# A change to a kernel

A Trainium2 kernel in Tile. Each change is traced through the code before it is run; then its result is given, and at the end why.

## The inputs

From the reference program:

~~~python
kernel_name = 'mk_cond_resid_d2_seqx_r8_66e575'
~~~

The reference program's inputs, by name, type and shape:

~~~text
x: float32 [8, 128, 512]
itok_B_0_15: int32 [8]
itok_Bx16_0_63: int32 [8, 16]
itok_B_207_1644: int32 [8]
L0_cond_weight: float32 [16, 512, 512]
L1_cond_Wq: float32 [4096, 512]
L1_cond_Wk: float32 [1024, 512]
L1_cond_Wv: float32 [1024, 512]
L1_cond_Wo: float32 [512, 4096]
L1_cond_q_norm_w: float32 [128]
L1_cond_k_norm_w: float32 [128]
L1_cond_k_cache: float32 [64, 32, 8, 128]
L1_cond_v_cache: float32 [64, 32, 8, 128]
~~~

## The kernel

This version passes the check below. Parts that the changes do not touch are left out, as marked.

~~~python
import math
from contextlib import ExitStack
import numpy as np
import concourse.bass as bass
import concourse.tile as tile
from concourse import mybir
from concourse.masks import make_identity
from concourse._compat import with_exitstack
FP = mybir.dt.float32
I32 = mybir.dt.int32
AF = mybir.ActivationFunctionType
ALU = mybir.AluOpType
AX = mybir.AxisListType
PSUM = bass.MemoryType.PSUM
P = 128
B = 8
S = 128
HID = 512
KC = HID // P
D = 128
HQ, HK = 32, 8
REP = HQ // HK
PAGES, PSIZE, NPP = 64, 32, 16
L = NPP * PSIZE
LC = L // P
LA = L + S
Q4 = P // 4
NC = LA // P
QK = LA // 4
NADAPT = 16
G = 4
GK = HK // G
GQ = HQ // G
THETA = 10000.0
EPS = 1e-6
SCALE = 1.0 / float(np.sqrt(D))
FAR = 1e30
# ... lines 38 to 40 left out
ROUND = 1.5 * 2**23
PI_BELOW = 3.1415925
# ... lines 43 to 61 left out
):
    nc = tc.nc
    H2 = D // 2
    GW = GK * D
    def pool(name, bufs=1, **kw):
        return ctx.enter_context(tc.tile_pool(name=name, bufs=bufs, **kw))
# ... lines 68 to 70 left out
    facing = pool("facing", 2)
    lora = pool("lora")
    cache = pool("cache")
    values_p = pool("values", 2)
    news = pool("news", 3)
    work = pool("work")
    probs = pool("probs", 3)
    turned = pool("turned", 2)
    pts = pool("pts")
    small = pool("small", 2)
    xch = pool("xch", 3, space=bass.MemoryType.DRAM)
    ps_sc = pool("ps_sc", 2, space=PSUM)
    ps_mm = pool("ps_mm", 4, space=PSUM)
    ctx.enter_context(tc.manual_schedule())
    ids_i = const.tile([P, B], I32, name="ids_i")
    nc.sync.dma_start(out=ids_i, in_=adapter_ids.partition_broadcast(P))
    acc = [const.tile([P, HID], FP, name=f"acc_{b}") for b in range(B)]
    x1T = [const.tile([P, KC, S], FP, name=f"x1T_{b}") for b in range(B)]
    def load_x(b, eng=None):
        (eng or nc.sync).dma_start(out=acc[b], in_=x[b])
    load_x(0, nc.scalar)
    len_i = const.tile([P, B], I32, name="len_i")
    nc.scalar.dma_start(out=len_i, in_=seqlens.partition_broadcast(P))
    ivf = const.tile([P, H2], FP, name="ivf")
    nc.scalar.dma_start(out=ivf, in_=inv_freq.partition_broadcast(P))
    def weight_rows(kind, g, n, m=1):
        if kind == "kv":
            src = wk if n < 2 else wv
            lo = g * GW + (n % 2) * P
            return src[lo : lo + m * P, :]
        if kind in ("q0", "q1"):
            lo = (g * GQ + 4 * int(kind[1])) * D + n * P
            return wq[lo : lo + m * P, :]
        half = int(kind[1])
        lo = (g * GQ + 4 * half) * D
        return wo[n * P : (n + m) * P, lo : lo + 4 * D]
    raw = {}
    first = {}
    for kind, pl, tag in (("kv", turned, "tp"), ("lora", turned, "tp"), ("q0", pts, "pT")):
        t = pl.tile([P, 4, REP, QK], FP, tag=tag, name=f"raw_{kind}")
        first[kind] = t.rearrange("p a r k -> p (a r k)")[:, 0 : 4 * HID]
    t = wts.tile([P, 4, 4, 4, Q4], FP, tag="o1", name="raw_q1")
    first["q1"] = t.rearrange("p n b c j -> p (n b c j)")
    def load_first(kind, n, m, eng):
        eng.dma_start(
            out=first[kind][:, n * 512 : (n + m) * 512].rearrange("p (n i) -> p n i", n=m),
            in_=weight_rows(kind, 0, n, m).rearrange("(n p) i -> p n i", p=P),
        )
        for k in range(n, n + m):
            raw[kind, 0, k] = first[kind][:, k * 512 : (k + 1) * 512]
    load_first("kv", 0, 2, nc.sync)
    load_first("kv", 2, 2, nc.scalar)
    bt_i = work.tile([P, 4, S], I32, tag="oT0", name="bt_i")
    bt_i = bt_i.rearrange("p a s -> p (a s)")[:, 0 : 4 * B * LC].rearrange("p (c q) -> p c q", q=4)
    nc.scalar.dma_start(
        out=bt_i.rearrange("p c q -> p (c q)"),
        in_=block_table.rearrange("b n -> (b n)").partition_broadcast(P),
    )
    wn = const.tile([P, 2, D], FP, name="wn")
    nc.scalar.dma_start(out=wn[:, 0, :], in_=q_norm_w.partition_broadcast(P))
    nc.scalar.dma_start(out=wn[:, 1, :], in_=k_norm_w.partition_broadcast(P))
    par = const.tile([P, 1], I32, name="par")
    nc.gpsimd.iota(par, pattern=[[0, 1]], base=0, channel_multiplier=1)
    ident = const.tile([P, P], FP, name="ident")
    make_identity(nc, ident)
    inner = const.tile([P, 1], FP, name="inner")
    quad = const.tile([P, 1], FP, name="quad")
    for a in range(4):
        rows = slice(Q4 * a, Q4 * a + Q4)
        nc.gpsimd.iota(
            inner[rows, :],
            pattern=[[0, 1]],
            base=0,
            channel_multiplier=1,
            allow_small_or_imprecise_dtypes=True,
        )
        nc.gpsimd.memset(quad[rows, :], float(a))
    key_no = const.tile([P, 4, LC, Q4], FP, name="key_no")
    nc.gpsimd.iota(
        key_no,
        pattern=[[1, 4], [P, LC], [4, Q4]],
        base=0,
        channel_multiplier=0,
        allow_small_or_imprecise_dtypes=True,
    )
    mhalf = const.tile([P, GQ + GK], FP, name="mhalf")
    nc.gpsimd.memset(mhalf, -0.5)
    masks = [const.tile([P, 4, NC, Q4], FP, name=f"mask_{n}") for n in range(2)]
    for m in masks:
        nc.gpsimd.memset(m[:, :, LC, :], 0.0)
    lora_ix = const.tile([P, B], I32, name="lora_ix")
    nc.vector.scalar_tensor_tensor(
        out=lora_ix,
        in0=ids_i,
        scalar=float(HID // 4),
        in1=par.to_broadcast([P, B]),
        op0=ALU.mult,
        op1=ALU.add,
    )
    lora_rows = lora_w.rearrange("m (p j) i -> (m p) (j i)", j=4)
    lraw = {}
    def gather_lora(b, dst=None):
        if dst is None:
            dst = lora.tile([P, 4, REP, QK], FP, tag="raw", name=f"lraw_{b}")
            dst = dst.rearrange("p a r k -> p (a r k)")[:, 0 : 4 * HID]
        lraw[b] = dst
        nc.gpsimd.indirect_dma_start(
            out=dst,
            out_offset=None,
            in_=lora_rows,
            in_offset=bass.IndirectOffsetOnAxis(ap=lora_ix[:, b : b + 1], axis=0),
        )
    steps = [(g, b) for g in range(G) for b in range(B)]
    last = len(steps) - 1
    TR = 0.11
    turns_at = {}
    def at(i, s, early, f, n=4):
        turns_at.setdefault((i + s // 8, s % 8), []).append((early, n * TR, f))
    for i, (g, b) in enumerate(steps):
        if i == 0:
            at(i, 1, True, lambda: turn_x1(1))
            at(i, 3, False, lambda: turn_q(0, 1))
            at(i, 7, False, lambda: turn_q(1, 0))
            for n, h in enumerate((5, 6, 6, 7)):
                at(i, h, False, lambda n=n: turn_weights(("o0", 0, n)))
            for n, h in enumerate((7, 8, 9, 10)):
                at(i, h, False, lambda n=n: turn_weights(("o1", 0, n)))
        if i == last:
            at(i - 1, 6, False, lambda: turn_q(last, 0))
            at(i, 2, True, lambda: turn_q(last, 1))
        at(i, 2, True, lambda i=i: turn_k(i, 1), 1)
        if i < last:
            at(i, 6 if i else 7, False, lambda i=i: turn_k(i + 1, 0), 1)
        if g == 0 and b + 2 < B:
            at(i, 0, True, lambda b=b: turn_x(b + 2))
            for c in range(KC):
                at(i, c if i else c + 2, False, lambda b=b, c=c: turn_lora(b + 2, c))
            at(i, 8, True, lambda b=b: turn_x1(b + 2))
    for turns in turns_at.values():
        turns.sort(key=lambda t: not t[0])
    turns_of, turn_when, reads_at = [], {}, {}
    def read_at(slot, key):
        reads_at.setdefault(slot, []).append(key)
    for g in range(1, G):
        before = 8 * B * (g - 1)
        for k, kind in enumerate(("kv", "q0", "q1")):
            for n in range(4):
                turn_when[before + 9 + 3 * (4 * k + n)] = len(turns_of)
                turns_of.append((kind, g, n))
                h = (2, 3, 5)[k]
                read_at(before + 8 * (B - 2) + h + n, (kind, g, n))
        for k, kind in enumerate(("o0", "o1")):
            for n in range(4):
                turn_when[before + 46 + 3 * (4 * k + n)] = len(turns_of)
                turns_of.append((kind, g, n))
                read_at(8 * (B * g + 1) + k + n, (kind, g, n))
    loaded = [0]
    def load_next(eng=nc.scalar):
        if loaded[0] < len(turns_of):
            key = turns_of[loaded[0]]
            loaded[0] += 1
            t = stage.tile([P, 512], FP, tag="st", name="st_{}_{}_{}".format(*key))
            eng.dma_start(out=t, in_=weight_rows(*key))
            raw[key] = t
    gather_lora(0, first["lora"])
    load_first("q0", 0, 4, nc.gpsimd)
    gather_lora(1)
    def more_loads():
        nc.vector.memset(first["q1"][:, 0:1], 0.0)
        load_first("q1", 0, 4, nc.sync)
        load_x(1)
        load_x(2)
        for k in range(2):
            for n in range(4):
                t = (acc, x1T)[k][B - 4 + n]
                raw[f"o{k}", 0, n] = t if k == 0 else t.rearrange("p c s -> p (c s)")
                nc.sync.dma_start(out=raw[f"o{k}", 0, n], in_=weight_rows(f"o{k}", 0, n))
    val_ix = const.tile([P, G, B * LC], I32, name="val_ix")
    key_ix = const.tile([P, G, B * LC], I32, name="key_ix")
    def row_numbers():
        sel = const.tile([P, 3], FP, name="sel")
        for k in range(3):
            nc.vector.tensor_scalar(sel[:, k : k + 1], inner, 8.0 * (k + 1), None, ALU.is_ge)
        sk = const.tile([P, 1], FP, name="sk")
        nc.vector.scalar_tensor_tensor(
            out=sk, in0=inner, scalar=4.0, in1=quad, op0=ALU.mult, op1=ALU.add
        )
        for k in range(3):
            nc.vector.scalar_tensor_tensor(
                out=sk, in0=sel[:, k : k + 1], scalar=-32.0, in1=sk, op0=ALU.mult, op1=ALU.add
            )
        nc.vector.tensor_scalar(sk, sk, float(G), None, ALU.mult)
        sv = const.tile([P, 1], FP, name="sv")
        nc.vector.tensor_scalar(sv, inner, float(G), None, ALU.mult)
        temp = work.tile([P, GK, D], FP, tag="k", name="pages").rearrange("p h d -> p (h d)")
        bt_f = temp[:, 0 : 4 * B * LC].rearrange("p (c q) -> p c q", q=4)
        page = temp[:, 4 * B * LC : 5 * B * LC]
        step = temp[:, 5 * B * LC : 6 * B * LC]
        nc.vector.tensor_copy(bt_f, bt_i)
        nc.vector.tensor_copy(page, bt_f[:, :, 0])
        for k in range(3):
            nc.vector.tensor_tensor(step, bt_f[:, :, k + 1], bt_f[:, :, k], ALU.subtract)
            nc.vector.scalar_tensor_tensor(
                out=page, in0=step, scalar=sel[:, k : k + 1], in1=page, op0=ALU.mult, op1=ALU.add
            )
        nc.vector.scalar_tensor_tensor(
            out=key_ix[:, 0, :],
            in0=page,
            scalar=float(PSIZE * G),
            in1=sk.to_broadcast([P, B * LC]),
            op0=ALU.mult,
            op1=ALU.add,
        )
        for r in range(4):
            rows = slice(32 * r, 32 * r + 32)
            nc.vector.scalar_tensor_tensor(
                out=val_ix[rows, 0, :],
                in0=bt_f[rows, :, r],
                scalar=float(PSIZE * G),
                in1=sv[rows, :].to_broadcast([32, B * LC]),
                op0=ALU.mult,
                op1=ALU.add,
            )
        for g in range(1, G):
            nc.vector.tensor_scalar(key_ix[:, g, :], key_ix[:, 0, :], float(g), None, ALU.add)
            nc.vector.tensor_scalar(val_ix[:, g, :], val_ix[:, 0, :], float(g), None, ALU.add)
    CW = const.tile([P, 2, B, D], FP, name="CW")
    SW = const.tile([P, 2, B, D], FP, name="SW")
    len_f = const.tile([P, B], FP, name="len_f")
    rope = {}
    def table_set(func):
        nc.scalar.activation(rope["one"], rope["one"], func)
    rope["one"] = const.tile([P, 1], FP, name="one")
    nc.gpsimd.memset(rope["one"], 0.0)
    def rope_angles():
        nc.vector.tensor_copy(len_f, len_i)
        par_f = const.tile([P, 1], FP, name="par_f")
        nc.vector.tensor_copy(par_f, par)
        pos = const.tile([P, B], FP, name="pos")
        nc.vector.tensor_scalar(pos, len_f, par_f, None, ALU.add)
        def temp(tag):
            t = work.tile([P, 4, D], FP, tag=tag, name=f"rope_{tag}")
            return t.rearrange("p h (u d) -> p (h u) d", u=2)
        ang, turns, sin, cos = temp("q0"), temp("q1"), temp("tq0"), temp("sw")
        nc.vector.tensor_tensor(
            ang,
            pos.unsqueeze(2).to_broadcast([P, B, H2]),
            ivf.unsqueeze(1).to_broadcast([P, B, H2]),
            ALU.mult,
        )
        nc.vector.tensor_scalar(turns, ang, 1.0 / (2 * math.pi), ROUND, ALU.mult, ALU.add)
        nc.vector.tensor_scalar(turns, turns, ROUND, None, ALU.subtract)
        for part in (TWO_PI_1, TWO_PI_2, TWO_PI_3):
            nc.vector.scalar_tensor_tensor(
                out=ang, in0=turns, scalar=-part, in1=ang, op0=ALU.mult, op1=ALU.add
            )
        nc.vector.tensor_scalar(ang, ang, PI_BELOW, -PI_BELOW, ALU.min, ALU.max)
        nc.scalar.activation(sin, ang, AF.Sin)
        nc.scalar.activation(cos, ang, AF.Abs)
        rope["sin"], rope["cos"] = sin, cos
    def rope_cos():
        cos = rope["cos"]
        nc.vector.tensor_scalar(cos, cos, -1.0, math.pi / 2, ALU.mult, ALU.add)
        nc.scalar.activation(cos, cos, AF.Sin)
        table_set(AF.Exp)
    def rope_table(n):
        sin, cos = rope["sin"], rope["cos"]
        if n == 0:
            nc.vector.tensor_scalar(wn[:, 0, :], wn[:, 0, :], -SCALE, None, ALU.mult)
        w1 = wn[:, n, 0:H2].unsqueeze(1).to_broadcast([P, B, H2])
        w2 = wn[:, n, H2:D].unsqueeze(1).to_broadcast([P, B, H2])
        nc.vector.tensor_tensor(SW[:, n, :, H2:D], sin, w1, ALU.mult)
        nc.vector.scalar_tensor_tensor(
            out=SW[:, n, :, 0:H2], in0=sin, scalar=-1.0, in1=w2, op0=ALU.mult, op1=ALU.mult
        )
        nc.vector.tensor_tensor(CW[:, n, :, 0:H2], cos, w1, ALU.mult)
        nc.vector.tensor_tensor(CW[:, n, :, H2:D], cos, w2, ALU.mult)
    pending, later, to_write = [], [], []
    UNIT = 0.86
    def transposed(name, blocks, dsts, copy=None, spare=False):
        if spare:
            t = ps_sc.tile([P, 1024], FP, tag="sc", name=name)[:, 0:HID]
        else:
            t = ps_mm.tile([P, HID], FP, tag="mm", name=name)
        t = t.rearrange("p (c n) -> p c n", c=4)
        for j, blk in enumerate(blocks):
            nc.tensor.transpose(t[:, j, :], blk, ident)
        for dst, lo, n in dsts:
            (copy or nc.scalar.copy)(dst, t[:, lo : lo + n, :])
    def chunks(ap):
        return [ap[:, c * P : (c + 1) * P] for c in range(KC)]
    wT = {}
    def turn_weights(key, copy=nc.scalar.copy):
        kind, a, n = key
        if n == 0:
            wT[kind] = wts.tile([P, 4, 4, 4, Q4], FP, tag=kind, name=f"w_{kind}_{a}")
        t = ps_mm.tile([P, HID], FP, tag="mm", name="wt_{}_{}_{}".format(*key))
        rows = raw.pop(key)
        for c in range(KC):
            nc.tensor.transpose(t[:, c * P : (c + 1) * P], rows[:, c * P : (c + 1) * P], ident)
        copy(
            wT[kind][:, n, :, :, :].rearrange("p b c j -> p c b j"),
            t.rearrange("p (c b j) -> p c b j", c=4, b=4),
        )
    def weights_of(kind, c):
        return wT[kind].rearrange("p n b c j -> p (n b) c j")[:, :, c, :]
    w_dram = {}
    def send_weights(kind, a, n):
        t = facing.tile([P, 4, 4, Q4], FP, tag="tw", name=f"tw_{kind}_{a}_{n}")
        nc.vector.transpose(t, raw.pop((kind, a, n)).rearrange("p (c i a) -> p a c i", c=4, a=4))
        if n == 0:
            w_dram[kind, a] = xch.tile([4, 4, P, 4 * Q4], FP, tag=f"xw_{kind}", name=f"xw_{kind}_{a}")
        return lambda: nc.scalar.dma_start(
            out=w_dram[kind, a][n].rearrange("b (i a) x -> (b i) (a x)", a=4),
            in_=t.rearrange("p a c j -> p (a c j)"),
        )
    def receive_weights(kind, a, n):
        if n == 0:
            wT[kind] = wts.tile([P, 4, 4, 4, Q4], FP, tag=kind, name=f"w_{kind}_{a}")
        nc.scalar.dma_start(
            out=wT[kind][:, n, :, :, :].rearrange("p b c j -> p b (c j)"),
            in_=w_dram[kind, a][n].rearrange("b p x -> p b x"),
        )
    def turn_lora(b, c, copy=None, spare=False):
        if c == 0:
            wT["lora"] = lora.tile([P, KC, 4, P], FP, tag="wT", name=f"wT_{b}")
        rows = lraw[b].rearrange("p (j i) -> p j i", j=4)
        transposed(
            f"lw_{b}_{c}",
            [rows[:, j, c * P : (c + 1) * P] for j in range(4)],
            [(wT["lora"][:, c, :, :], 0, 4)],
            copy,
            spare,
        )
    def turn_x(b, copy=None):
        transposed(f"x_{b}", chunks(acc[b]), [(x1T[b], 0, 4)], copy)
    def turn_x1(b, copy=None):
        transposed(f"x1_{b}", chunks(acc[b]), [(x1T[b], 0, 4)], copy)
    def group(name, pieces, after):
        y = [None]
        def piece(k, operands):
            if k == 0:
                if len(pending) > 1:
                    run(pending)
                y[0] = ps_mm.tile([P, HID], FP, tag="mm", name=name)
            lhsT, rhs = operands()
            nc.tensor.matmul(y[0], lhsT=lhsT, rhs=rhs, start=(k == 0), stop=(k == len(pieces) - 1))
            if k == len(pieces) - 1:
                after(y[0])
        return [(UNIT, lambda k=k, o=o: piece(k, o)) for k, o in enumerate(pieces)]
    def add_to_acc(b, store=False):
        def after(y):
            def add():
                nc.vector.tensor_tensor(acc[b], y, acc[b], ALU.add)
                if store:
                    nc.sync.dma_start(out=out[b], in_=acc[b])
            pending.append(add)
        return after
    def lora_y(b):
        def after(y):
            def add():
                a = acc[b].rearrange("s (p j) -> s j p", j=4)
                nc.vector.tensor_tensor(a, y.rearrange("s (j p) -> s j p", j=4), a, ALU.add)
            pending.append(add)
        return group(
            f"y_{b}",
            [
                lambda c=c: (x1T[b][:, c, :], wT["lora"][:, c, :, :].rearrange("k j p -> k (j p)"))
                for c in range(KC)
            ],
            after,
        )
    k_rows = k_cache.rearrange("n s (g h) d -> (n s g) (h d)", g=G)
    v_rows = v_cache.rearrange("n s (g h) d -> (n s g) (h d)", g=G)
    class Step:
        def __init__(self):
            self.kT, self.qT, self.q, self.pT, self.oT = {}, {}, {}, {}, {}
            self.scaled = set()
    st = [Step() for _ in steps]
    def gather(i, dst, src, rows, c):
        g, b = steps[i]
        at = b * LC + c
        nc.gpsimd.indirect_dma_start(
            out=dst[:, c, :],
            out_offset=None,
            in_=src,
            in_offset=bass.IndirectOffsetOnAxis(ap=rows[:, g, at : at + 1], axis=0),
        )
    def gather_k(i, c):
        s = st[i]
        if c == 0:
            s.kc = cache.tile([P, LC, GW], FP, tag="kc", name=f"kc_{i}")
        gather(i, s.kc, k_rows, key_ix, c)
    def gather_v(i, c):
        s = st[i]
        if c == 0:
            s.vc = values_p.tile([P, LC, GW], FP, tag="vc", name=f"vc_{i}")
        gather(i, s.vc, v_rows, val_ix, c)
    def make_mask(i):
        b = steps[i][1]
        nc.vector.tensor_scalar(
            masks[i % 2][:, :, 0:LC, :], key_no, len_f[:, b : b + 1], FAR, ALU.is_ge, ALU.mult
        )
    by_pe = {(0, 0), (0, 1), (1, 0), (last, 0), (last, 1)}
    def rotate(i, y, dst, ss, table, n, between=None):
# ... lines 476 to 478 left out
        sq = work.tile([P, D], FP, tag="sq", name=f"sq_{i}_{table}")
# ... lines 480 to 483 left out
        sw = work.tile([P, 4, D], FP, tag="sw", name=f"sw_{i}_{table}")
# ... lines 485 to 488 left out
        elif turned_order:
            cw = work.tile([P, 4, D], FP, tag=f"tq{n}", name=f"cw_{i}_{n}")
# ... lines 491 to 511 left out
    def norm_scales(i, n, width):
        s = st[i]
        ss = s.ss[n]
        rs = small.tile([P, 6], FP, tag=f"rs{n}", name=f"rs_{i}_{n}")
        nc.gpsimd.tensor_scalar(ss[:, 0:width], ss[:, 0:width], EPS, 1.0, ALU.add, ALU.mult)
        nc.gpsimd.tensor_tensor(rs[:, 0:width], ss[:, 0:width], mhalf[:, 0:width], ALU.pow)
        def rest():
            for h in range(4):
                q = s.q[n][:, h, :]
                nc.scalar.activation(q, q, AF.Identity, scale=rs[:, h : h + 1])
            if n == 0:
                for j in range(GK):
                    nc.vector.tensor_scalar(
                        s.k[:, j, :], s.k[:, j, :], rs[:, 4 + j : 5 + j], None, ALU.mult
                    )
            s.scaled.add(n)
            if (i, n) not in by_pe:
                later.append(lambda: send_q(i, n))
        pending.append(rest)
    def project(i, what):
        g, b = steps[i]
        s = st[i]
        def after_kv(y):
            s.k = work.tile([P, GK, D], FP, tag="k", name=f"k_{i}")
            s.vn = news.tile([P, GW], FP, tag="vn", name=f"vn_{i}")
            s.ss = [
                small.tile([P, 6], FP, tag=f"ss{n}", name=f"ss_{i}_{n}") for n in range(2)
            ]
            def rest():
                nc.scalar.copy(s.vn, y[:, GW : 2 * GW])
                rotate(i, y, s.k, s.ss[0][:, 4:6], 1, 0)
            pending.append(rest)
        def after_q(n):
            def after(y):
                s.q[n] = work.tile([P, 4, D], FP, tag=f"q{n}", name=f"q_{i}_{n}")
                def rest():
                    rotate(
                        i,
                        y,
                        s.q[n],
                        s.ss[n][:, 0:4],
                        0,
                        n,
                        lambda: norm_scales(i, n, 6 if n == 0 else 4),
                    )
                pending.append(rest)
            return after
        after = after_kv if what == "kv" else after_q(int(what[1]))
        return group(
            f"pj_{i}_{what}",
            [lambda c=c: (x1T[b][:, c, :], weights_of(what, c)) for c in range(KC)],
            after,
        )
    def turn_kc(i, j, copy=None):
        s = st[i]
        s.kT[j] = work.tile([P, 4, NC, Q4], FP, tag=f"kT{j}", name=f"kT_{i}_{j}")
        t = ps_mm.tile([P, HID], FP, tag="mm", name=f"kct_{i}_{j}")
        t = t.rearrange("d (c a i) -> d c a i", c=LC, a=4)
        for c in range(LC):
            nc.tensor.transpose(
                t[:, c, :, :].rearrange("d a i -> d (a i)"), s.kc[:, c, j * D : (j + 1) * D], ident
            )
        (copy or nc.scalar.copy)(s.kT[j][:, :, 0:LC, :].rearrange("d a c i -> d c a i"), t)
    def turn_k(i, j, copy=None):
        s = st[i]
        t = ps_mm.tile([P, HID], FP, tag="mm", name=f"kt_{i}_{j}")
        t = t[:, 0:P].rearrange("d (i a) -> d i a", a=4)
        nc.tensor.transpose(t.rearrange("d i a -> d (i a)"), s.k[:, j, :], ident)
        (copy or nc.scalar.copy)(s.kT[j][:, :, LC, :].rearrange("d a i -> d i a"), t)
    def turn_q(i, n, copy=None):
        s = st[i]
        assert n in s.scaled
        s.qT[n] = work.tile([P, 4, 4, Q4], FP, tag=f"qT{n}", name=f"qT_{i}_{n}")
        t = ps_mm.tile([P, HID], FP, tag="mm", name=f"qt_{i}_{n}")
        for h in range(4):
            nc.tensor.transpose(t[:, h * S : (h + 1) * S], s.q[n][:, h, :], ident)
        (copy or nc.scalar.copy)(
            s.qT[n].rearrange("d b h q -> d h b q"), t.rearrange("d (h b q) -> d h b q", h=4, b=4)
        )
    to_read = []
    def send_k(i):
        s = st[i]
        tk = work.tile([P, 4, GK, LC * Q4], FP, tag="tk", name=f"tk_{i}")
# ... lines 595 to 599 left out
        s.xk = xch.tile([4, P, GK, LC * Q4], FP, tag="xk", name=f"xk_{i}")
# ... lines 601 to 604 left out
    def receive_k(i, j):
        s = st[i]
        s.kT[j] = work.tile([P, 4, NC, Q4], FP, tag=f"kT{j}", name=f"kT_{i}_{j}")
        nc.sync.dma_start(
            out=s.kT[j][:, :, 0:LC, :].rearrange("d b c k -> d b (c k)"),
            in_=s.xk[:, :, j, :].rearrange("b d x -> d b x"),
        )
    def send_q(i, n):
        s = st[i]
        tq = work.tile([P, 4, 4, Q4], FP, tag=f"tq{n}", name=f"tq_{i}_{n}")
        nc.vector.transpose(tq, s.q[n].rearrange("p h (a d) -> p a h d", a=4))
        xq = xch.tile([4, P, 4, Q4], FP, tag=f"xq{n}", name=f"xq_{i}_{n}")
        nc.sync.dma_start(
            out=xq.rearrange("b (i a) h q -> (b i) (a h q)", a=4),
            in_=tq.rearrange("p a h q -> p (a h q)"),
        )
        def receive():
            s.qT[n] = work.tile([P, 4, 4, Q4], FP, tag=f"qT{n}", name=f"qT_{i}_{n}")
            nc.sync.dma_start(
                out=s.qT[n].rearrange("d b h q -> d b (h q)"),
                in_=xq.rearrange("b d h q -> d b (h q)"),
            )
        to_read.append((now[0], receive))
    now = [0]
    def values(i, j):
        s = st[i]
        def operands(c):
            pT = s.pT[j].rearrange("p b r (c q) -> p c (b r) q", c=NC)
            v = s.vc[:, c, :] if c < LC else s.vn
            return v[:, j * D : (j + 1) * D], pT[:, c, :, :]
        def after(o):
            s.oT[j] = work.tile([P, REP, S], FP, tag=f"oT{j}", name=f"oT_{i}_{j}")
            pending.append(lambda: nc.scalar.copy(s.oT[j].rearrange("p h s -> p (h s)"), o))
        return group(f"o_{i}_{j}", [lambda c=c: operands(c) for c in range(NC)], after)
    def output(i):
        g, b = steps[i]
        s = st[i]
        return group(
            f"out_{i}",
            [
                lambda h=h: (s.oT[h // 4][:, h % 4, :], weights_of(f"o{h // 4}", h % 4))
                for h in range(GQ)
            ],
            add_to_acc(b, g == G - 1),
        )
    class Unit:
        pass
    def turn_p(u, r):
        if r == 0:
            u.tp = turned.tile([P, 4, REP, QK], FP, tag="tp", name=f"tp_{u.i}_{u.j}")
        nc.vector.transpose(u.tp[:, :, r, :], u.p.pop(r).rearrange("q (a k) -> q a k", a=4))
    def turn_p_pe(u, r):
        if r == 0:
            u.pT = turned.tile([P, 4, REP, QK], FP, tag="tp", name=f"pT_{u.i}_{u.j}")
            st[u.i].pT[u.j] = u.pT
        t = ps_sc.tile([P, 1024], FP, tag="sc", name=f"pt_{u.i}_{r}")
        p = u.p.pop(r)
        for c in range(NC):
            nc.tensor.transpose(t[:, c * P : (c + 1) * P], p[:, c * P : (c + 1) * P], ident)
        nc.scalar.copy(
            u.pT[:, :, r, :].rearrange("p b (c q) -> p c b q", c=NC),
            t[:, 0:LA].rearrange("p (c b q) -> p c b q", c=NC, b=4),
        )
    def send(u):
        u.scr = xch.tile([4, P, REP * QK], FP, tag="xp", name=f"xp_{u.i}_{u.j}")
        nc.sync.dma_start(
            out=u.scr.rearrange("b (i a) x -> (b i) (a x)", a=4),
            in_=u.tp.rearrange("p a r k -> p (a r k)"),
        )
    def receive(u):
        pl, tag = (lora, "raw") if u.j and u.i >= B - 3 else (pts, "pT")
        pT = pl.tile([P, 4, REP, QK], FP, tag=tag, name=f"pT_{u.i}_{u.j}")
        nc.sync.dma_start(
            out=pT.rearrange("p b r k -> p b (r k)"), in_=u.scr.rearrange("b p x -> p b x")
        )
        st[u.i].pT[u.j] = pT
    def run(queue):
        calls = list(queue)
        queue.clear()
        for f in calls:
            f()
    both = [0]
    def either(dst, src):
        both[0] += 1
        if both[0] % 2:
            nc.scalar.copy(dst, src)
        else:
            nc.vector.tensor_copy(dst, src)
    def flush(pieces=()):
        for _, f in pieces:
            f()
        while pending:
            run(pending)
    on_act, on_vec = nc.scalar.copy, nc.vector.tensor_copy
    table_set(AF.Sin)
    rope_angles()
    more_loads()
    row_numbers()
    turn_x(0, on_act)
    for n in range(4):
        turn_weights(("kv", 0, n), on_act)
    rope_cos()
    rope_table(1)
    for c in range(LC):
        gather_k(0, c)
    for c in range(LC):
        gather_v(0, c)
    for c in range(KC):
        turn_lora(0, c, on_act)
    for _, f in lora_y(0):
        f()
    for n in range(4):
        turn_weights(("q0", 0, n), on_act)
    flush()
    turn_x1(0, on_vec)
    rope_table(0)
    for n in range(2):
        turn_weights(("q1", 0, n), on_act)
    for what in ("kv", "q0"):
        for _, f in project(0, what):
            f()
        run(pending)
    for n in range(2, 4):
        turn_weights(("q1", 0, n), on_act)
    turn_x(1, on_act)
    for c in range(KC):
        turn_lora(1, c, on_act if c < 2 else on_vec, True)
    for j in range(GK):
        turn_kc(0, j, on_vec)
    run(pending)
    for c in range(LC):
        gather_k(1, c)
    gather_lora(2)
    for _, f in lora_y(1):
        f()
    for _ in range(3):
        load_next()
    turn_q(0, 0, on_act)
    turn_k(0, 0, on_act)
    run(pending)
    make_mask(0)
    make_mask(0)
    prev = None
    for i, (g, b) in enumerate(steps):
        s = st[i]
        main = []
        if i == 0:
            main += project(0, "q1")
        early = i >= B - 2
        if i and not early:
            main += values(i - 1, 0)
        if i < last:
            main += project(i + 1, "kv") + project(i + 1, "q0")
        if early:
            main += values(i - 1, 0)
        if i == last:
            main += output(i - 2)
        if g == 0 and b + 2 < B and i:
            main += lora_y(b + 2)
        if i and not early:
            main += values(i - 1, 1)
        if i < last:
            main += project(i + 1, "q1")
        if early:
            main += values(i - 1, 1)
        if i == 0:
            main += lora_y(2)
        if i and i != last - 1:
            main += output(i - 1)
        unit = None
        for h in range(8):
            j, r = h // 4, h % 4
            if r == 0:
                unit = Unit()
                unit.i, unit.j, unit.p = i, j, {}
                unit.mn, unit.sm, unit.rc = (
                    small.tile([P, REP], FP, tag=t, name=f"{t}_{i}_{j}") for t in ("mn", "sm", "rc")
                )
            sc = ps_sc.tile([P, 1024], FP, tag="sc", name=f"sc_{i}_{h}")
            for lo, hi in ((0, L), (L, LA)):
                nc.tensor.matmul(
                    sc[:, lo:hi],
                    lhsT=s.qT[j][:, r, :, :].rearrange("d h q -> d (h q)"),
                    rhs=s.kT[j].rearrange("d a c i -> d (a c i)")[:, lo:hi],
                    start=True,
                    stop=True,
                )
            p = probs.tile([P, LA], FP, tag="p", name=f"p_{i}_{h}")
            unit.p[r] = p
            one = slice(r, r + 1)
            nc.vector.tensor_tensor_reduce(
                out=p,
# ... lines 797 to 834 left out
            if h == (1 if i else 3) and i < last:
                send_k(i + 1)
            if h == 4 and i < last:
                receive_k(i + 1, 0)
            ahead = sum(c for k in range(h + 1, 8) for _, c, _ in turns_at.get((i, k), []))
            mine = sum(t[1] for t in turns)
            share = (sum(c for c, _ in main) + ahead + mine) / (8 - h) - mine
            took = 0.0
            while main and (h == 7 or took + main[0][0] / 2 <= share):
                cost, f = main.pop(0)
                f()
                took += cost
            for early, _, f in turns:
                if not early:
                    f()
            if i == last and h > 4:
                turn_p_pe(*prev)
            nc.vector.reciprocal(unit.rc[:, one], unit.sm[:, one])
            q = p
            if i == last and j == 1:
                unit.p[r] = probs.tile([P, LA], FP, tag="p", name=f"pk_{h}")
                p = p.rearrange("q (a c i) -> q a c i", a=4, c=NC)
                q = unit.p[r].rearrange("q (c i a) -> q a c i", a=4, c=NC)
            nc.gpsimd.tensor_scalar(q, p, unit.rc[:, one], 1.0, ALU.mult, ALU.mult)
            prev = (unit, r)
            if i < last:
                k = h - 2 if i else h - 4
                if k in (0, 1) and i + 1 < last:
                    gather_k(i + 2, 2 * k)
                    gather_k(i + 2, 2 * k + 1)
                if h in (5, 6):
                    gather_v(i + 1, 2 * h - 10)
                    gather_v(i + 1, 2 * h - 9)
                if h == 6:
                    pending.append(lambda i=i: make_mask(i + 1))
            if g == 0 and h == 6 and b + 3 < B:
                load_x(b + 3)
                gather_lora(b + 3)
            if 8 * i + h - 1 in turn_when:
                load_next()
    run(pending)
    pieces = output(last)
    for part in (values(last, 0), pieces[0:4], values(last, 1), pieces[4:]):
        for _, f in part:
            f()
        run(pending)
        if prev is not None:
            turn_p_pe(*prev)
            prev = None
_INS = [
    "x",
# ... lines 886 to 898 left out
_OUT = ((B, S, HID), "float32")
def _inv_freq():
    e = np.arange(0, D, 2, dtype=np.float32) / np.float32(D)
    power = np.power(THETA, e.astype(np.float64)).astype(np.float32)
    return np.float32(1.0) / power
def kernel(**inputs):
# ... lines 905 to 909 left out
    args = [
        nc.dram_tensor(name, a.shape, mybir.dt.from_np(a.dtype), kind="ExternalInput").ap()
# ... lines 912 to 914 left out
    args.append(
        nc.dram_tensor("out_0_dram", shape, mybir.dt.from_np(np.dtype(dtype)), kind="ExternalOutput").ap()
# ... lines 917 to 922 left out
~~~

## The check

Each version is built for the chip and then run in the instruction-level simulator with its race detector on. The run must end, and the outputs must be finite and agree with the reference within bounds. A version can fail by a data race, a semaphore race, a deadlock, NaN or inf, wrong values, a read of memory that it has not written, or a refusal by the build. The simulator fills memory that was never written with NaN and refuses most reads of bytes that still belong to an earlier tile. Tile gives a tile its slot at its first write; tiles of one tag take their slots in the order in which the code first writes them, while other ready work may be reordered; a deadlock over slots is found when the kernel is built.

## Change 1, to the kernel above

~~~diff
--- before.py
+++ after.py
@@ -83,7 +83,6 @@
     ps_mm = pool("ps_mm", 4, space=PSUM)
     ctx.enter_context(tc.manual_schedule())
     ids_i = const.tile([P, B], I32, name="ids_i")
-    nc.sync.dma_start(out=ids_i, in_=adapter_ids.partition_broadcast(P))
     acc = [const.tile([P, HID], FP, name=f"acc_{b}") for b in range(B)]
     x1T = [const.tile([P, KC, S], FP, name=f"x1T_{b}") for b in range(B)]
     def load_x(b, eng=None):
@@ -118,8 +117,37 @@
         )
         for k in range(n, n + m):
             raw[kind, 0, k] = first[kind][:, k * 512 : (k + 1) * 512]
+    lraw = {}
+    def load_lora(b, dst):
+        n = nc.values_load(
+            adapter_ids.unsqueeze(0)[:, b : b + 1],
+            engines=[mybir.EngineType.SP],
+            min_val=0,
+            max_val=NADAPT - 1,
+            skip_runtime_bounds_check_because="an adapter's number is below the number of adapters",
+        )
+        lraw[b] = dst
+        nc.sync.dma_start(
+            out=dst.rearrange("p (j i) -> p j i", j=4),
+            in_=lora_w[bass.ds(n, 1), :, :].rearrange("m (p j) i -> p (m j) i", j=4),
+        )
+    def lora_tile(b):
+        t = lora.tile([P, 4, REP, QK], FP, tag="raw", name=f"lraw_{b}")
+        return t.rearrange("p a r k -> p (a r k)")[:, 0 : 4 * HID]
+    load_lora(0, first["lora"])
     load_first("kv", 0, 2, nc.sync)
     load_first("kv", 2, 2, nc.scalar)
+    load_first("q0", 0, 4, nc.sync)
+    load_x(1)
+    load_lora(1, lora_tile(1))
+    load_first("q1", 0, 4, nc.sync)
+    load_x(2)
+    for k in range(2):
+        for n in range(4):
+            t = (acc, x1T)[k][B - 4 + n]
+            raw[f"o{k}", 0, n] = t if k == 0 else t.rearrange("p c s -> p (c s)")
+            nc.sync.dma_start(out=raw[f"o{k}", 0, n], in_=weight_rows(f"o{k}", 0, n))
+    nc.scalar.dma_start(out=ids_i, in_=adapter_ids.partition_broadcast(P))
     bt_i = work.tile([P, 4, S], I32, tag="oT0", name="bt_i")
     bt_i = bt_i.rearrange("p a s -> p (a s)")[:, 0 : 4 * B * LC].rearrange("p (c q) -> p c q", q=4)
     nc.scalar.dma_start(
@@ -127,8 +155,6 @@
         in_=block_table.rearrange("b n -> (b n)").partition_broadcast(P),
     )
     wn = const.tile([P, 2, D], FP, name="wn")
-    nc.scalar.dma_start(out=wn[:, 0, :], in_=q_norm_w.partition_broadcast(P))
-    nc.scalar.dma_start(out=wn[:, 1, :], in_=k_norm_w.partition_broadcast(P))
     par = const.tile([P, 1], I32, name="par")
     nc.gpsimd.iota(par, pattern=[[0, 1]], base=0, channel_multiplier=1)
     ident = const.tile([P, P], FP, name="ident")
@@ -158,24 +184,14 @@
     masks = [const.tile([P, 4, NC, Q4], FP, name=f"mask_{n}") for n in range(2)]
     for m in masks:
         nc.gpsimd.memset(m[:, :, LC, :], 0.0)
+    nc.gpsimd.dma_start(out=wn[:, 1, :], in_=k_norm_w.partition_broadcast(P))
+    nc.gpsimd.dma_start(out=wn[:, 0, :], in_=q_norm_w.partition_broadcast(P))
     lora_ix = const.tile([P, B], I32, name="lora_ix")
-    nc.vector.scalar_tensor_tensor(
-        out=lora_ix,
-        in0=ids_i,
-        scalar=float(HID // 4),
-        in1=par.to_broadcast([P, B]),
-        op0=ALU.mult,
-        op1=ALU.add,
-    )
     lora_rows = lora_w.rearrange("m (p j) i -> (m p) (j i)", j=4)
-    lraw = {}
-    def gather_lora(b, dst=None):
-        if dst is None:
-            dst = lora.tile([P, 4, REP, QK], FP, tag="raw", name=f"lraw_{b}")
-            dst = dst.rearrange("p a r k -> p (a r k)")[:, 0 : 4 * HID]
-        lraw[b] = dst
+    def gather_lora(b):
+        lraw[b] = lora_tile(b)
         nc.gpsimd.indirect_dma_start(
-            out=dst,
+            out=lraw[b],
             out_offset=None,
             in_=lora_rows,
             in_offset=bass.IndirectOffsetOnAxis(ap=lora_ix[:, b : b + 1], axis=0),
@@ -205,7 +221,7 @@
             at(i, 0, True, lambda b=b: turn_x(b + 2))
             for c in range(KC):
                 at(i, c if i else c + 2, False, lambda b=b, c=c: turn_lora(b + 2, c))
-            at(i, 8, True, lambda b=b: turn_x1(b + 2))
+            at(i, 8 if i else 9, True, lambda b=b: turn_x1(b + 2))
     for turns in turns_at.values():
         turns.sort(key=lambda t: not t[0])
     turns_of, turn_when, reads_at = [], {}, {}
@@ -215,15 +231,14 @@
         before = 8 * B * (g - 1)
         for k, kind in enumerate(("kv", "q0", "q1")):
             for n in range(4):
-                turn_when[before + 9 + 3 * (4 * k + n)] = len(turns_of)
+                turn_when[before + 9 + 5 * (4 * k + n) // 2] = len(turns_of)
                 turns_of.append((kind, g, n))
-                h = (2, 3, 5)[k]
-                read_at(before + 8 * (B - 2) + h + n, (kind, g, n))
-        for k, kind in enumerate(("o0", "o1")):
-            for n in range(4):
-                turn_when[before + 46 + 3 * (4 * k + n)] = len(turns_of)
-                turns_of.append((kind, g, n))
-                read_at(8 * (B * g + 1) + k + n, (kind, g, n))
+                read_at(before + 8 * (B - 2) + (2, 4, 7)[k] + n, (kind, g, n))
+        for n, slot in enumerate((39, 42, 45, 62, 64, 66, 68, 70)):
+            key = (f"o{n // 4}", g, n % 4)
+            turn_when[before + slot] = len(turns_of)
+            turns_of.append(key)
+            read_at(8 * (B * g + 1) + n - n // 4 * 2, key)
     loaded = [0]
     def load_next(eng=nc.scalar):
         if loaded[0] < len(turns_of):
@@ -232,22 +247,10 @@
             t = stage.tile([P, 512], FP, tag="st", name="st_{}_{}_{}".format(*key))
             eng.dma_start(out=t, in_=weight_rows(*key))
             raw[key] = t
-    gather_lora(0, first["lora"])
-    load_first("q0", 0, 4, nc.gpsimd)
-    gather_lora(1)
-    def more_loads():
-        nc.vector.memset(first["q1"][:, 0:1], 0.0)
-        load_first("q1", 0, 4, nc.sync)
-        load_x(1)
-        load_x(2)
-        for k in range(2):
-            for n in range(4):
-                t = (acc, x1T)[k][B - 4 + n]
-                raw[f"o{k}", 0, n] = t if k == 0 else t.rearrange("p c s -> p (c s)")
-                nc.sync.dma_start(out=raw[f"o{k}", 0, n], in_=weight_rows(f"o{k}", 0, n))
     val_ix = const.tile([P, G, B * LC], I32, name="val_ix")
     key_ix = const.tile([P, G, B * LC], I32, name="key_ix")
-    def row_numbers():
+    rows_of = {}
+    def row_parts():
         sel = const.tile([P, 3], FP, name="sel")
         for k in range(3):
             nc.vector.tensor_scalar(sel[:, k : k + 1], inner, 8.0 * (k + 1), None, ALU.is_ge)
@@ -264,36 +267,27 @@
         nc.vector.tensor_scalar(sv, inner, float(G), None, ALU.mult)
         temp = work.tile([P, GK, D], FP, tag="k", name="pages").rearrange("p h d -> p (h d)")
         bt_f = temp[:, 0 : 4 * B * LC].rearrange("p (c q) -> p c q", q=4)
-        page = temp[:, 4 * B * LC : 5 * B * LC]
-        step = temp[:, 5 * B * LC : 6 * B * LC]
+        rows_of.update(sel=sel, sk=sk, sv=sv, bt_f=bt_f)
+        for k, name in enumerate(("key", "step", "val")):
+            rows_of[name] = temp[:, (4 + k) * B * LC : (5 + k) * B * LC]
+    def row_numbers():
+        sel, sk, sv, bt_f = (rows_of[n] for n in ("sel", "sk", "sv", "bt_f"))
+        key, step, val = (rows_of[n] for n in ("key", "step", "val"))
         nc.vector.tensor_copy(bt_f, bt_i)
-        nc.vector.tensor_copy(page, bt_f[:, :, 0])
         for k in range(3):
-            nc.vector.tensor_tensor(step, bt_f[:, :, k + 1], bt_f[:, :, k], ALU.subtract)
-            nc.vector.scalar_tensor_tensor(
-                out=page, in0=step, scalar=sel[:, k : k + 1], in1=page, op0=ALU.mult, op1=ALU.add
-            )
-        nc.vector.scalar_tensor_tensor(
-            out=key_ix[:, 0, :],
-            in0=page,
-            scalar=float(PSIZE * G),
-            in1=sk.to_broadcast([P, B * LC]),
-            op0=ALU.mult,
-            op1=ALU.add,
-        )
+            nc.gpsimd.tensor_tensor(step, bt_f[:, :, k + 1], bt_f[:, :, k], ALU.subtract)
+            nc.gpsimd.tensor_scalar(step, step, sel[:, k : k + 1], 1.0, ALU.mult, ALU.mult)
+            nc.gpsimd.tensor_tensor(key, key if k else bt_f[:, :, 0], step, ALU.add)
+        nc.gpsimd.tensor_scalar(key, key, float(PSIZE * G), sk, ALU.mult, ALU.add)
         for r in range(4):
             rows = slice(32 * r, 32 * r + 32)
-            nc.vector.scalar_tensor_tensor(
-                out=val_ix[rows, 0, :],
-                in0=bt_f[rows, :, r],
-                scalar=float(PSIZE * G),
-                in1=sv[rows, :].to_broadcast([32, B * LC]),
-                op0=ALU.mult,
-                op1=ALU.add,
-            )
-        for g in range(1, G):
-            nc.vector.tensor_scalar(key_ix[:, g, :], key_ix[:, 0, :], float(g), None, ALU.add)
-            nc.vector.tensor_scalar(val_ix[:, g, :], val_ix[:, 0, :], float(g), None, ALU.add)
+            nc.gpsimd.tensor_scalar(
+                val[rows, :], bt_f[rows, :, r], float(PSIZE * G), sv[rows, :], ALU.mult, ALU.add
+            )
+    def row_tables(groups):
+        for g in groups:
+            nc.vector.tensor_scalar(key_ix[:, g, :], rows_of["key"], float(g), None, ALU.add)
+            nc.vector.tensor_scalar(val_ix[:, g, :], rows_of["val"], float(g), None, ALU.add)
     CW = const.tile([P, 2, B, D], FP, name="CW")
     SW = const.tile([P, 2, B, D], FP, name="SW")
     len_f = const.tile([P, B], FP, name="len_f")
@@ -406,24 +400,27 @@
         transposed(f"x_{b}", chunks(acc[b]), [(x1T[b], 0, 4)], copy)
     def turn_x1(b, copy=None):
         transposed(f"x1_{b}", chunks(acc[b]), [(x1T[b], 0, 4)], copy)
-    def group(name, pieces, after):
+    def group(name, pieces, after, width=HID):
         y = [None]
         def piece(k, operands):
             if k == 0:
                 if len(pending) > 1:
                     run(pending)
-                y[0] = ps_mm.tile([P, HID], FP, tag="mm", name=name)
+                y[0] = ps_mm.tile([P, HID], FP, tag="mm", name=name)[:, 0:width]
             lhsT, rhs = operands()
             nc.tensor.matmul(y[0], lhsT=lhsT, rhs=rhs, start=(k == 0), stop=(k == len(pieces) - 1))
             if k == len(pieces) - 1:
                 after(y[0])
         return [(UNIT, lambda k=k, o=o: piece(k, o)) for k, o in enumerate(pieces)]
-    def add_to_acc(b, store=False):
+    def add_to_acc(b, store=False, half=None):
+        cols = slice(0, HID) if half is None else slice(256 * half, 256 * half + 256)
         def after(y):
             def add():
-                nc.vector.tensor_tensor(acc[b], y, acc[b], ALU.add)
+                nc.vector.tensor_tensor(acc[b][:, cols], y, acc[b][:, cols], ALU.add)
                 if store:
-                    nc.sync.dma_start(out=out[b], in_=acc[b])
+                    (nc.scalar if half else nc.sync).dma_start(
+                        out=out[b][:, cols], in_=acc[b][:, cols]
+                    )
             pending.append(add)
         return after
     def lora_y(b):
@@ -626,7 +623,7 @@
             )
         to_read.append((now[0], receive))
     now = [0]
-    def values(i, j):
+    def values(i, j, at_once=False):
         s = st[i]
         def operands(c):
             pT = s.pT[j].rearrange("p b r (c q) -> p c (b r) q", c=NC)
@@ -634,18 +631,25 @@
             return v[:, j * D : (j + 1) * D], pT[:, c, :, :]
         def after(o):
             s.oT[j] = work.tile([P, REP, S], FP, tag=f"oT{j}", name=f"oT_{i}_{j}")
-            pending.append(lambda: nc.scalar.copy(s.oT[j].rearrange("p h s -> p (h s)"), o))
+            def copy():
+                nc.scalar.copy(s.oT[j].rearrange("p h s -> p (h s)"), o)
+            if at_once:
+                copy()
+            else:
+                pending.append(copy)
         return group(f"o_{i}_{j}", [lambda c=c: operands(c) for c in range(NC)], after)
-    def output(i):
+    def output(i, half=None):
         g, b = steps[i]
         s = st[i]
+        cols = slice(0, 16) if half is None else slice(8 * half, 8 * half + 8)
         return group(
             f"out_{i}",
             [
-                lambda h=h: (s.oT[h // 4][:, h % 4, :], weights_of(f"o{h // 4}", h % 4))
+                lambda h=h: (s.oT[h // 4][:, h % 4, :], weights_of(f"o{h // 4}", h % 4)[:, cols, :])
                 for h in range(GQ)
             ],
-            add_to_acc(b, g == G - 1),
+            add_to_acc(b, g == G - 1, half),
+            HID if half is None else HID // 2,
         )
     class Unit:
         pass
@@ -696,27 +700,30 @@
         while pending:
             run(pending)
     on_act, on_vec = nc.scalar.copy, nc.vector.tensor_copy
+    row_parts()
     table_set(AF.Sin)
+    turn_x(0, on_act)
+    for c in range(KC):
+        turn_lora(0, c, on_act)
+    for n in range(2):
+        turn_weights(("kv", 0, n), on_act)
+    row_numbers()
     rope_angles()
-    more_loads()
-    row_numbers()
-    turn_x(0, on_act)
-    for n in range(4):
-        turn_weights(("kv", 0, n), on_act)
-    rope_cos()
-    rope_table(1)
+    row_tables((0,))
     for c in range(LC):
         gather_k(0, c)
     for c in range(LC):
         gather_v(0, c)
-    for c in range(KC):
-        turn_lora(0, c, on_act)
+    rope_cos()
     for _, f in lora_y(0):
         f()
+    for n in range(2, 4):
+        turn_weights(("kv", 0, n), on_act)
     for n in range(4):
         turn_weights(("q0", 0, n), on_act)
     flush()
     turn_x1(0, on_vec)
+    rope_table(1)
     rope_table(0)
     for n in range(2):
         turn_weights(("q1", 0, n), on_act)
@@ -732,6 +739,15 @@
     for j in range(GK):
         turn_kc(0, j, on_vec)
     run(pending)
+    row_tables(range(1, G))
+    nc.vector.scalar_tensor_tensor(
+        out=lora_ix,
+        in0=ids_i,
+        scalar=float(HID // 4),
+        in1=par.to_broadcast([P, B]),
+        op0=ALU.mult,
+        op1=ALU.add,
+    )
     for c in range(LC):
         gather_k(1, c)
     gather_lora(2)
@@ -742,7 +758,6 @@
     turn_q(0, 0, on_act)
     turn_k(0, 0, on_act)
     run(pending)
-    make_mask(0)
     make_mask(0)
     prev = None
     for i, (g, b) in enumerate(steps):
@@ -765,11 +780,14 @@
             main += values(i - 1, 1)
         if i < last:
             main += project(i + 1, "q1")
-        if early:
+        if early and i < last:
             main += values(i - 1, 1)
         if i == 0:
             main += lora_y(2)
-        if i and i != last - 1:
+        if i == last:
+            pieces = output(i - 1)
+            main += pieces[:3] + values(i - 1, 1, True) + pieces[3:]
+        elif i and i != last - 1:
             main += output(i - 1)
         unit = None
         for h in range(8):
@@ -858,13 +876,12 @@
             nc.gpsimd.tensor_scalar(q, p, unit.rc[:, one], 1.0, ALU.mult, ALU.mult)
             prev = (unit, r)
             if i < last:
-                k = h - 2 if i else h - 4
-                if k in (0, 1) and i + 1 < last:
-                    gather_k(i + 2, 2 * k)
-                    gather_k(i + 2, 2 * k + 1)
-                if h in (5, 6):
-                    gather_v(i + 1, 2 * h - 10)
-                    gather_v(i + 1, 2 * h - 9)
+                if i + 1 < last and h in ((3, 5) if i else (4, 5)):
+                    c = 0 if h < 5 else 2
+                    gather_k(i + 2, c)
+                    gather_k(i + 2, c + 1)
+                for c in {6: (0, 1), 7: (2, 3)}.get(h, ()) if i else (range(LC) if h == 7 else ()):
+                    gather_v(i + 1, c)
                 if h == 6:
                     pending.append(lambda i=i: make_mask(i + 1))
             if g == 0 and h == 6 and b + 3 < B:
@@ -873,8 +890,9 @@
             if 8 * i + h - 1 in turn_when:
                 load_next()
     run(pending)
-    pieces = output(last)
-    for part in (values(last, 0), pieces[0:4], values(last, 1), pieces[4:]):
+    halves = [output(last, half) for half in range(2)]
+    both = halves[0][0:4] + halves[1][0:4]
+    for part in (values(last, 0), both, values(last, 1), halves[0][4:], halves[1][4:]):
         for _, f in part:
             f()
         run(pending)
~~~

### Trace

1. Inventory, in diff order.
- `ids_i` moves from the sync queue to the scalar queue.
- `load_lora` is new: a register load on SP and a dynamically indexed DMA for adapters 0 and 1. The loads of q0, q1, x1, x2 and o0/o1 move up onto sync.
- `wn` is loaded by gpsimd. `lora_ix` is computed later. `gather_lora` loses its `dst`.
- `turn_x1(2)` moves from slot 8 to 9. The `turn_when` and `read_at` slots change.
- `more_loads` goes, together with its memset of `first["q1"]`.
- `row_numbers` splits into `row_parts`, `row_numbers` (gpsimd) and `row_tables`. The temp tile "pages" (pool `work`, tag "k") now holds `key`, `step` and `val`.
- `group`, `add_to_acc` and `output` gain halves and a width. `values` gains `at_once`.
- The prologue is reordered, `row_tables(range(1, G))` comes late, and one `make_mask(0)` goes.
- The last step nests a `values` group inside `output`. The gather slots and the tail change.

2. Direct lora load. Does it match the gather? The gather reads row `id*128+p` of `(m p) (j i)`. The new source is `lora_w[bass.ds(n, 1)]`, with p outer and j over 4 rows of 512. Both give partition p rows 4p..4p+3, 2048 elements. `m` has size 1, so grouping `(m j)` leaves four rows. `lraw[b] = dst` is set before `turn_lora(0, c)`. The contents agree.

3. Early loads. Do they overwrite anything live? o0 goes to `acc[4..7]` and o1 to `x1T[4..7]`. `load_x(4)` comes at step 1, h=6 (slot 14), while `turn_weights(("o0",0,0))` is at slot 5. `turn_x(4)` writes `x1T[4]` at step 2, slot 16, while o1 piece 0 is read at slot 7. For b=5 the slots are 22 and 24 against 6 and 8. `load_x(1)` and `load_x(2)` precede `turn_x(1)` and `turn_x(2)`. The reads come first.

4. `wn` and `lora_ix`. `rope_table` reads `wn` after both gpsimd DMAs. `lora_ix` is first read by `gather_lora(2)`, which follows its new `scalar_tensor_tensor`; `ids_i` and `par` are written earlier. Adapters 0 and 1 no longer use `lora_ix`. No unwritten read appears.

5. Row arithmetic. With k=0, `key = bt_f[:,:,0] + step*sel0`; k=1 and 2 add to it. Then `key*128 + sk`, where PSIZE*G = 128. `val = bt_f[rows,:,r]*128 + sv`. Group g adds g, including 0 for g=0, so the values equal the old ones. All operands are in SBUF, so the gpsimd ban on PSUM is not touched. The width is 7*32 = 224 columns of GK*D = 256, so it fits.

6. Lifetime of "pages". `temp = work.tile([P, GK, D], FP, tag="k", name="pages")`, and `work = pool("work")` has bufs=1. Views `rows_of["key"]` and `rows_of["val"]` belong to that tile. Its last reads were formerly inside `row_numbers()`, before any projection. Now `row_tables((0,))` reads it early and `row_tables(range(1, G))` reads it again later. Is another tag "k" tile written in between?

7. Prologue by hand. `row_parts`, `row_numbers`, `row_tables((0,))`, gathers, `lora_y(0)`, `flush()`, `turn_x1(0)`, rope tables. Then `for what in ("kv", "q0")` emits `project(0, what)` and `run(pending)`. The kv group's `after_kv` makes `s.k = work.tile([P, GK, D], FP, tag="k", name="k_0")`. The following `run(pending)` calls `rotate(i, y, s.k, ...)`, whose destination is `s.k`. The q0 trip then runs rotate with `between` = `norm_scales(0, 0, 6)`, which appends its `rest`. The `run(pending)` after `turn_kc` executes that rest: `nc.vector.tensor_scalar(s.k[:, j, :], s.k[:, j, :], rs[...], None, ALU.mult)` for j=0,1. Only after it comes `row_tables(range(1, G))`, six VectorE reads of "pages".

8. Slot consequences. The tag has one slot, and "pages" was first written long before, by `tensor_copy(bt_f, bt_i)`. `k_0` can take the slot only when every accessor of "pages" is done, including the six late reads. VectorE has, in written order, the `s.k` scaling (which needs `k_0` written) and then the late reads. VectorE is a strict FIFO by the Trainium skill's TensorE page. The `k_0` write waits for the late reads, the scaling waits for the `k_0` write, and the late reads stand behind the scaling. That is a cycle.

9. Does it depend on the left-out lines of `rotate`? Which engine writes `s.k` first is partly left out. The printed scaling on VectorE closes the cycle whichever engine that is, so long as rotate fills `dst`.

10. Could reordering dissolve it? The late reads depend only on `key` and `val`, which were ready long before, so a free scheduler could lift them above `k_0`. The kernel, however, opens `ctx.enter_context(tc.manual_schedule())`, whose name indicates that the written order per engine is kept. Under that reading no lift occurs. This is the one uncertainty.

11. Other "work" temporaries: `bt_i` (oT0) is last read in `row_numbers`. `sin` (tq0) and `cos` (sw) are last read by `rope_table(0)`, before the first rotate. `ang` (q0) and `turns` (q1) end in `rope_angles`. These tags have no such inversion.

12. Pool "turned" and `first["q1"]`. kv and lora raw fill the two "tp" slots and are read before the loop. `first["q1"]` holds tag "o1" and is read by the q1 turns, ahead of `turn_weights(("o1",0,0))` at slot 7. Removing the memset takes away only a delaying write; the DMA still fills the columns.

13. Last step. `pieces[:3]` use h=0..2 of `oT[0]`; `values(30, 1, True)` then writes `oT[1]` at its last piece by an immediate copy, before `pieces[3:]` reaches h=4. The two open groups hold separate `ps_mm` tiles, so separate banks, and a `start` in one does not clear the other's bits. `output(29)` reads its `oT[1]` earlier in `main`.

14. Tail. The halves use 256 columns each in their own "mm" tile. Two half tiles plus one value tile are within 4. Piece indices 0..3 read `oT[0]`, copied by the `run(pending)` after `values(last, 0)`; 4..7 read `oT[1]`. `cols` 0:8 and 8:16 of the (n b) axis times Q4=32 give 256 columns each. `acc` columns and stores match.

15. Gathers. For i>0, `gather_v(i+1)` now lands at h=6 and 7, with "vc" at two slots, still ahead of its use at step i+2. `gather_k(i+2)` falls at h=3 and 5, after `send_k(i+1)` at h=1; for i=0, h=4 follows h=3. The order holds.

16. Weighing: the arithmetic, the tail and the nested groups hold up. The late `row_tables(range(1, G))` reads a one-slot tile whose successor `k_0` is already needed by earlier VectorE work. The forecast is a slot deadlock found at build, with scheduler reordering as the only escape.

Verdict before the run: it deadlocks (chance of passing: 14 in 100).

### Result

The version deadlocked.

~~~text
DeadlockException: Deadlock detected!
Tile k_0_390 (needed by I-399, InstTensorTensor from kernel.py::488) is waiting for a slot of tag 'k' of pool 'work' (bufs=1); all of that tag's slots are held by pages_204.
Tile y_1_509 (needed by I-510, InstMatmult from kernel.py::411) is waiting for a slot of tag 'mm' of pool 'ps_mm' (bufs=4); all of that tag's slots are held by kct_0_0_466, kct_0_1_473, pj_0_kv_385, pj_0_q0_403.
If the tiles on a line above must be live at the same time, raise bufs= for their tag or give some of them another tag.
  line 936, in kernel: with tile.TileContext(nc) as tc:
~~~

## Trying a fix

Step 8 found this: `pages_204` holds the only "k" slot that `k_0_390` needs. `y_1_509`'s four "mm" holders wait behind the same cycle. "pages" needs a slot free through the late tables; "oT1" has one, first rewritten in step 1, as `bt_i` borrows "oT0".

~~~diff
--- before.py
+++ after.py
@@ -266,5 +266,5 @@
         sv = const.tile([P, 1], FP, name="sv")
         nc.vector.tensor_scalar(sv, inner, float(G), None, ALU.mult)
-        temp = work.tile([P, GK, D], FP, tag="k", name="pages").rearrange("p h d -> p (h d)")
+        temp = work.tile([P, GK, D], FP, tag="oT1", name="pages").rearrange("p h d -> p (h d)")
         bt_f = temp[:, 0 : 4 * B * LC].rearrange("p (c q) -> p c q", q=4)
         rows_of.update(sel=sel, sk=sk, sv=sv, bt_f=bt_f)
~~~

`k_0` no longer waits for the late `row_tables`, so the `s.k` scaling and the `kct_0_0` and `kct_0_1` copies can go on. The "pages" tile has 256 columns against 512 in "oT1", so space does not grow. The next owner, `oT_0_1`, comes after the late reads. The remaining risk is a left-out use of "oT1", or a later fault that the deadlock hid in the reordered gathers, weight slots or tail. Chance of passing: 85 in 100.

The patched version passed the check.

The run confirms that moving "pages" to "oT1" ends the deadlock at build and that the rest of the change passes with it; the patched version was not run on a chip. The patch cures the fault and keeps the late tables, with "pages" borrowing a slot first needed again by `oT_0_1`. No left-out use of "oT1" made the check fail, and no hidden fault showed.

## Why change 1 failed

A one-slot tag can pass to its next tile only after the last access of the present one, so that access must not stand behind work that needs the next tile. The rule comes from the message and from `bufs=1`, the default of `work`. In the earlier passing kernel `row_numbers()` made its last read of "pages" before any projection.

On a chip. The build stops while the instructions are being ordered, so no program exists and nothing reaches a chip.

The trace in hindsight. Steps 6 to 8 decided it, and they hold: one slot, late reads of "pages", and `k_0` wanted earlier. Step 8 closes the cycle through the scaling of `s.k`. That link stands in the code, but the held `kct` tiles show that VectorE likely stopped earlier, since the `turn_kc` copies precede the scaling. Step 9 rested on left-out lines of `rotate`, and step 10 guessed from the name `manual_schedule`. The result settles both doubts: `k_0` is needed by an instruction of line 488, which by the line shift of the diff is among the left-out lines of `rotate`, and no reordering lifted the late reads. The trace named no second fault, and the patched version's pass showed none.

To carry over. When reads of a temporary are moved later in a manually scheduled kernel, check its tag's slot count and find the tile that must take its slot, which with one slot is the next tile first written under that tag. If that write, or work depending on it, precedes the moved reads on their engine, or if the moved reads wait for such work on another engine, the slot cannot be freed.
